# A change to a kernel

A Trainium2 kernel in Tile for eight cores. Each change is traced through the code before it is run; then its result is given, and at the end why.

## The inputs

From the reference program:

~~~python
kernel_name = 'mk_seq_preln_d1_jaxref_r4_3f6865'
~~~

The reference program's inputs, by name, type and shape, before any split over the cores:

~~~text
L0_attn_x: bfloat16 [8, 1024, 256]
L0_attn_Wq: bfloat16 [256, 256]
L0_attn_bq: bfloat16 [256]
L0_attn_Wk: bfloat16 [256, 256]
L0_attn_bk: bfloat16 [256]
L0_attn_Wv: bfloat16 [256, 256]
L0_attn_bv: bfloat16 [256]
L0_attn_Wo: bfloat16 [256, 256]
L0_attn_bo: bfloat16 [256]
L0_attn_dp_w1: bfloat16 [256, 128]
L0_attn_dp_b1: bfloat16 [128]
L0_attn_ln_g: bfloat16 [128]
L0_attn_ln_b: bfloat16 [128]
L0_attn_dp_w2: bfloat16 [128, 1]
L0_attn_dp_b2: bfloat16 [1]
L0_attn_g_w1: bfloat16 [1, 16]
L0_attn_g_b1: bfloat16 [16]
L0_attn_g_w2: bfloat16 [16, 1]
L0_attn_g_b2: bfloat16 [1]
L0_ffn_gate_w: bfloat16 [8, 256]
L0_ffn_gate_bias: bfloat16 [8]
L0_ffn_w1: bfloat16 [8, 128, 256]
L0_ffn_w2: bfloat16 [8, 256, 128]
L0_ffn_w3: bfloat16 [8, 128, 256]
L0_ffn_shared_gate_w: bfloat16 [256, 256]
L0_ffn_shared_up_w: bfloat16 [256, 256]
L0_ffn_shared_down_w: bfloat16 [256, 256]
~~~

## The kernel

This version passes the check below.

~~~python
import concourse.bass as bass
import concourse.tile as tile
from concourse import mybir
from concourse.kernels.custom_comms.mesh import tile_mesh_allgather_device
from concourse.masks import make_identity
BF = mybir.dt.bfloat16
HF = mybir.dt.float16
F32 = mybir.dt.float32
ACTF = mybir.ActivationFunctionType
ALU = mybir.AluOpType
AX = mybir.AxisListType
S = 1024
E = 256
NB = 8
H = 16
EPS = 1e-5
SHIFT = 24.0
GROUPS = [list(range(8))]
def input_shard_spec():
    w = ("core_a", "core_b", "hbm")
    return {
        "L0_attn_x": (w, None, None),
        "L0_ffn_w1": (w, None, None),
        "L0_ffn_w2": (w, None, None),
        "L0_ffn_w3": (w, None, None),
        "L0_ffn_shared_gate_w": (w, None),
        "L0_ffn_shared_up_w": (w, None),
        "L0_ffn_shared_down_w": (w, None),
    }
CHUNKS = [(0, 2), (2, 2), (4, 2), (6, 1), (7, 1)]
LAG = 2
def kernel(tc, ins, outs):
    nc = tc.nc
    out = outs[0]
    a = {k[len("L0_attn_"):]: v[:] for k, v in ins.items() if k.startswith("L0_attn_")}
    f = {k[len("L0_ffn_"):]: v[:] for k, v in ins.items() if k.startswith("L0_ffn_")}
    V, G, A, T = nc.vector, nc.gpsimd, nc.scalar, nc.tensor
    with (
        tc.sbuf_pool(name="const", bufs=1) as cp,
        tc.sbuf_pool(name="big", bufs=1) as bp,
        tc.sbuf_pool(name="work", bufs=2) as wp,
        tc.sbuf_pool(name="pp", bufs=18) as ppool,
        tc.tile_pool(name="dr", bufs=2, space=bass.MemoryType.DRAM) as drp,
        tc.psum_pool(name="ps_s", bufs=2) as ps_s,
        tc.psum_pool(name="ps_o", bufs=1) as ps_o,
        tc.psum_pool(name="ps_f", bufs=2) as ps_f,
        tc.psum_pool(name="ps_a", bufs=1) as ps_a,
    ):
        def pf(shape, dt=F32):
            return ps_f.tile(shape, dt, name="pf", tag="pf")
        def pa(shape, dt=F32):
            return ps_a.tile(shape, dt, name="pa", tag="pa")
        x_sb = bp.tile([128, NB, E], BF, name="x_sb")
        xr = a["x"][0].rearrange("(b p) e -> p b e", p=128)
        def load(eng, name, shape, src):
            t = cp.tile(shape, BF, name=name)
            eng.dma_start(out=t[:], in_=src)
            return t
        def bcast(eng, name, n, src):
            t = cp.tile([128, n], BF, name=name)
            eng.dma_start(out=t[:], in_=src.partition_broadcast(128))
            return t
        SY, AC = nc.sync, nc.scalar
        SY.dma_start(out=x_sb[:, 0:2, :], in_=xr[:, 0:2, :])
        wk = load(AC, "wk", [128, 2, E], a["Wk"].rearrange("(k p) d -> p k d", p=128))
        bk = load(SY, "bk", [128, 2], a["bk"].rearrange("(c p) -> p c", p=128))
        wq = load(SY, "wq", [128, 2, E], a["Wq"].rearrange("(k p) d -> p k d", p=128))
        AC.dma_start(out=x_sb[:, 2:8, :], in_=xr[:, 2:8, :])
        bq = load(SY, "bq", [128, 2], a["bq"].rearrange("(c p) -> p c", p=128))
        wvh = cp.tile([128, 2, 384], BF, name="wvh")
        AC.dma_start(out=wvh[:, :, 256:384], in_=a["dp_w1"].rearrange("(k p) d -> p k d", p=128))
        SY.dma_start(out=wvh[:, :, 0:256], in_=a["Wv"].rearrange("(k p) d -> p k d", p=128))
        bvh = cp.tile([128, 384], BF, name="bvh")
        AC.dma_start(out=bvh[:, 256:384], in_=a["dp_b1"].partition_broadcast(128))
        SY.dma_start(out=bvh[:, 0:256], in_=a["bv"].partition_broadcast(128))
        w1n = load(SY, "w1n", [128, E], f["w1"][0])
        w3n = load(SY, "w3n", [128, E], f["w3"][0])
        w2n = load(SY, "w2n", [128, 2, 128], f["w2"][0].rearrange("(j p) f -> p j f", p=128))
        shn = cp.tile([96, E], BF, name="shn")
        for i, n_ in enumerate(("shared_gate_w", "shared_up_w", "shared_down_w")):
            SY.dma_start(out=shn[32 * i:32 * i + 32, :], in_=f[n_])
        gv = cp.tile([128, 3], BF, name="gv")
        SY.dma_start(out=gv[:, 0:1], in_=a["ln_g"].rearrange("(p o) -> p o", o=1))
        SY.dma_start(out=gv[:, 1:2], in_=a["ln_b"].rearrange("(p o) -> p o", o=1))
        SY.dma_start(out=gv[:, 2:3], in_=a["dp_w2"])
        dpb2 = bcast(SY, "dpb2", 1, a["dp_b2"])
        gw1 = bcast(SY, "gw1", 16, a["g_w1"].rearrange("o h -> (o h)"))
        gb1 = bcast(SY, "gb1", 16, a["g_b1"])
        gw2 = bcast(SY, "gw2", 16, a["g_w2"].rearrange("h o -> (h o)"))
        gb2 = bcast(SY, "gb2", 1, a["g_b2"])
        wo = load(SY, "wo", [128, 2, E], a["Wo"].rearrange("(k p) d -> p k d", p=128))
        bo = bcast(SY, "bo", E, a["bo"])
        gbias = bcast(SY, "gbias", 8, f["gate_bias"])
        gwn = load(SY, "gwn", [8, E], f["gate_w"])
        mhalf = cp.tile([128, 8], F32, name="mhalf")
        G.memset(mhalf[:], -0.5)
        ident = cp.tile([128, 128], BF, name="ident")
        make_identity(nc, ident[:])
        identh = cp.tile([128, 128], HF, name="identh")
        G.tensor_copy(identh[:], ident[:])
        nshift = cp.tile([128, 1], F32, name="nshift")
        G.memset(nshift[:], -SHIFT)
        hm8 = cp.tile([128, 8], HF, name="hm8")
        G.memset(hm8[:], 1.0)
        G.affine_select(out=hm8[:], in_=hm8[:], pattern=[[-16, 8]], compare_op=ALU.is_ge, fill=0.0, base=0, channel_multiplier=1)
        G.affine_select(out=hm8[:], in_=hm8[:], pattern=[[16, 8]], compare_op=ALU.is_ge, fill=0.0, base=15, channel_multiplier=-1)
        hm = cp.tile([128, 8, 256], HF, name="hm")
        bkf = cp.tile([128, 2], F32, name="bkf")
        gvf = cp.tile([128, 2], F32, name="gvf")
        def rstd_of(var, n, name):
            r = wp.tile([128, n], F32, name=name)
            ve = wp.tile([128, n], F32, name=name + "e")
            V.tensor_scalar(ve[:], var, EPS, None, ALU.add)
            G.tensor_tensor(r[:], ve[:], mhalf[:, 0:n], ALU.pow)
            return r
        xnT = bp.tile([128, 2, S], HF, name="xnT")
        kT = bp.tile([128, 2, S], HF, name="kT")
        qm = [bp.tile([128, 8, S], HF, name=f"qm{c}") for c in range(2)]
        def ln_stats(u0, nu):
            nb = 2 * nu
            mv = wp.tile([128, nb, 2], F32, name=f"mv{nu}", bufs=1)
            sts = []
            for bi in range(nb):
                st = wp.tile([128, 6], F32, name="st", bufs=6)
                V.bn_stats(out=st[:], in_=x_sb[:, 2 * u0 + bi, :])
                sts.append(st)
            for bi in range(nb):
                V.bn_aggr(out=mv[:, bi, :], in_=sts[bi][:])
            return mv, rstd_of(mv[:, :, 1], nb, f"rs{nu}")
        def ln_norm(u, mv, rs, i0):
            xn = wp.tile([128, 2, E], HF, name="xn", bufs=3)
            for bi in range(2):
                i = i0 + bi
                V.tensor_scalar(xn[:, bi, :], x_sb[:, 2 * u + bi, :], mv[:, i, 0:1], rs[:, i:i + 1], ALU.subtract, ALU.mult)
            pt = pf([128, 2, 256], HF)
            for j in range(2):
                for bi in range(2):
                    T.transpose(pt[:, j, bi * 128:(bi + 1) * 128], xn[:, bi, j * 128:(j + 1) * 128], identh[:])
            return pt
        def ln_evict(u, pt, on_act):
            dst = xnT[:, :, u * 256:(u + 1) * 256]
            if on_act:
                A.copy(dst, pt[:])
            else:
                V.tensor_copy(dst, pt[:])
        def qk_unit(u, on_act):
            t0 = u * 256
            for w, bias, is_k in ((wk, bk, True), (wq, bq, False)):
                p = pf([128, 2, 256], F32)
                for c in range(2):
                    for k in range(2):
                        T.matmul(p[:, c, :], w[:, k, c * 128:(c + 1) * 128], xnT[:, k, t0:t0 + 256], start=(k == 0), stop=(k == 1))
                if is_k and on_act:
                    for c in range(2):
                        A.activation(kT[:, c, t0:t0 + 256], p[:, c, :], ACTF.Identity, bias=bkf[:, c:c + 1])
                elif is_k:
                    V.tensor_tensor(kT[:, :, t0:t0 + 256], p[:], bias[:, :, None].to_broadcast([128, 2, 256]), ALU.add)
                else:
                    q = wp.tile([128, 2, 256], HF, name="q")
                    V.tensor_tensor(q[:], p[:], bias[:, :, None].to_broadcast([128, 2, 256]), ALU.add)
                    for c in range(2):
                        V.tensor_tensor(qm[c][:, :, t0:t0 + 256], q[:, c, None, :].to_broadcast([128, 8, 256]), hm[:], ALU.mult)
        vp = bp.tile([128, NB, H, 17], HF, name="vp")
        gate = bp.tile([128, NB], F32, name="gate")
        hv = bp.tile([128, NB, 384], HF, name="hv")
        mvh = bp.tile([128, NB, 2], F32, name="mvh")
        def vh_block(b):
            p = pf([128, 384], F32)
            for k in range(2):
                T.matmul(p[:], xnT[:, k, b * 128:(b + 1) * 128], wvh[:, k, :], start=(k == 0), stop=(k == 1))
            V.tensor_tensor(hv[:, b, :], p[:], bvh[:], ALU.add)
        def h_stats(b):
            st = wp.tile([128, 6], F32, name="sth", bufs=4)
            V.bn_stats(out=st[:], in_=hv[:, b, 256:384])
            V.bn_aggr(out=mvh[:, b, :], in_=st[:])
        def gate_path(fill1, fill2):
            r = rstd_of(mvh[:, :, 1], 8, "rh")
            fill1()
            pt = pa([128, NB, 128], HF)
            for b in range(NB):
                hn = wp.tile([128, 128], HF, name="hn", bufs=3)
                V.tensor_scalar(hn[:], hv[:, b, 256:384], mvh[:, b, 0:1], r[:, b:b + 1], ALU.subtract, ALU.mult)
                T.transpose(pt[:, b, :], hn[:], identh[:])
            hg = wp.tile([128, NB, 128], HF, name="hg", bufs=1)
            A.activation(hg[:], pt[:], ACTF.Gelu, scale=gvf[:, 0:1], bias=gvf[:, 1:2])
            fill2()
            pd = pf([128, NB], F32)
            for b in range(NB):
                T.matmul(pd[:, b:b + 1], hg[:, b, :], gv[:, 2:3], start=True, stop=True)
            dr = wp.tile([128, NB], F32, name="dr", bufs=1)
            V.tensor_scalar(dr[:], pd[:], dpb2[:, 0:1], None, ALU.add)
            g1 = wp.tile([128, NB, 16], F32, name="g1", bufs=1)
            V.tensor_tensor(g1[:], dr[:, :, None].to_broadcast([128, NB, 16]), gw1[:, None, :].to_broadcast([128, NB, 16]), ALU.mult)
            V.tensor_tensor(g1[:], g1[:], gb1[:, None, :].to_broadcast([128, NB, 16]), ALU.add)
            g2 = wp.tile([128, NB, 16], F32, name="g2", bufs=1)
            A.activation(g2[:], g1[:], ACTF.Gelu)
            V.tensor_tensor(g2[:], g2[:], gw2[:, None, :].to_broadcast([128, NB, 16]), ALU.mult)
            g3 = wp.tile([128, NB], F32, name="g3", bufs=1)
            V.tensor_reduce(g3[:], g2[:], AX.X, ALU.add)
            V.tensor_scalar(g3[:], g3[:], gb2[:, 0:1], None, ALU.add)
            A.activation(gate[:], g3[:], ACTF.Tanh)
            for b in range(4):
                V.tensor_scalar(vp[:, b, :, 0:16], hv[:, b, 0:256].rearrange("p (h d) -> p h d", d=16), gate[:, b:b + 1], None, ALU.mult)
            for b in range(4, 8):
                G.tensor_tensor(vp[:, b, :, 0:16], hv[:, b, 0:256].rearrange("p (h d) -> p h d", d=16),
                                gate[:, b:b + 1, None].to_broadcast([128, 16, 16]), ALU.mult)
        wmine = bp.tile([128, 960], BF, name="wmine")
        wall = bp.tile([128, 8, 960], BF, name="wall")
        gwT = bp.tile([128, 2, 8], BF, name="gwT")
        thr8 = cp.tile([128, 8, 8], F32, name="thr8")
        sel = cp.tile([8, 8, 128], HF, name="sel")
        def late_consts():
            G.memset(thr8[:], 0.0)
            G.affine_select(out=thr8[:], in_=thr8[:], pattern=[[-1, 8], [1, 8]], compare_op=ALU.is_ge, fill=-1e-37, base=0, channel_multiplier=0)
            G.memset(sel[:], 1.0)
            G.affine_select(out=sel[:], in_=sel[:], pattern=[[-1, 8], [0, 128]], compare_op=ALU.is_equal, fill=0.0, base=0, channel_multiplier=1)
        wsh = bp.tile([128, 2, 2, 256], BF, name="wsh")
        def weight_prep():
            p = pa([128, 960], BF)
            for i, s_ in enumerate([w1n[:, 0:128], w1n[:, 128:256], w3n[:, 0:128], w3n[:, 128:256], w2n[:, 0, :], w2n[:, 1, :]]):
                T.transpose(p[:, i * 128:(i + 1) * 128], s_, ident[:])
            for j in range(2):
                T.transpose(p[:, 768 + j * 96:768 + (j + 1) * 96], shn[:, j * 128:(j + 1) * 128], ident[0:96, 0:96])
            A.copy(wmine[:], p[:])
            tile_mesh_allgather_device(tc, wall[:], wmine[:], "R p f -> S p R f", replica_groups=GROUPS)
        def weight_tail():
            for j in range(2):
                for i in range(2):
                    o = 768 + j * 96 + i * 32
                    G.tensor_copy(wsh[:, i, j, :].rearrange("p (r f) -> p r f", f=32), wall[:, :, o:o + 32])
            p2 = pa([128, 2, 8], BF)
            for j in range(2):
                T.transpose(p2[:, j, :], gwn[:, j * 128:(j + 1) * 128], ident[0:8, 0:8])
            V.tensor_copy(gwT[:], p2[:])
        def up_w(e, which, j):
            if e < 8:
                o = which * 256 + j * 128
                return wall[:, e, o:o + 128]
            k = e - 8
            return wsh[:, which, j, k * 128:(k + 1) * 128]
        def down_w(e):
            if e < 8:
                return wall[:, e, 512:768]
            o = 768 + (e - 8) * 96 + 64
            return wall[:, :, o:o + 32]
        x2 = bp.tile([128, NB, E], F32, name="x2")
        oT = bp.tile([128, 2, S], HF, name="oT")
        fin = bp.tile([128, NB, E], BF, name="fin")
        def tiles_of(ci):
            qb0, nqb = CHUNKS[ci]
            for c in range(2):
                for kb in range(qb0 + nqb):
                    skip = max(0, kb - qb0)
                    w = (nqb - skip) * 128
                    per = 1024 // w
                    for h0 in range(0, 8, per):
                        yield (ci, c, kb, skip, w, list(range(h0, h0 + per)))
        def qk_exp(t):
            ci, c, kb, skip, w, hs = t
            qb0, nqb = CHUNKS[ci]
            qs = (qb0 + skip) * 128
            n = len(hs)
            s = ps_s.tile([128, n, w], F32, name="s", tag="s")
            per = 512 // w
            for h0 in range(0, n, per):
                T.matmul(s[:, h0:h0 + per, :], kT[:, c, kb * 128:(kb + 1) * 128],
                         qm[c][:, hs[h0]:hs[h0] + per, qs:qs + w], start=True, stop=True)
            p = ppool.tile([128, n, w], BF, name="p", tag="p")
            A.activation(p[:], s[:], ACTF.Exp, bias=nshift[:], scale=0.25)
            if kb >= qb0:
                G.affine_select(out=p[:, :, 0:128], in_=p[:, :, 0:128], pattern=[[0, n], [1, 128]],
                                compare_op=ALU.is_ge, fill=0.0, base=0, channel_multiplier=-1)
            return p
        obs = {}
        def pv(t, p):
            ci, c, kb, skip, w, hs = t
            qb0, nqb = CHUNKS[ci]
            first = (ci, c) not in obs
            if first:
                obs[(ci, c)] = ps_o.tile([128, nqb, 8, 17], F32, name="ob", tag="ob")
            ob = obs[(ci, c)]
            for hi, h in enumerate(hs):
                for qi in range(nqb - skip):
                    qb = qi + skip
                    T.matmul(ob[:, qb, h, :], p[:, hi, qi * 128:(qi + 1) * 128], vp[:, kb, c * 8 + h, :],
                             start=first, stop=(kb == qb0 + qb), skip_group_check=True)
                    first = False
            if kb == qb0 + nqb - 1 and hs[-1] == 7:
                rc = wp.tile([128, nqb, 8], F32, name="rc")
                V.reciprocal(rc[:], ob[:, :, :, 16])
                on = wp.tile([128, nqb, 8, 16], HF, name="on")
                V.tensor_tensor(on[:], ob[:, :, :, 0:16], rc[:, :, :, None].to_broadcast([128, nqb, 8, 16]), ALU.mult)
                pt = pa([128, nqb * 128], HF)
                for qb in range(nqb):
                    T.transpose(pt[:, qb * 128:(qb + 1) * 128], on[:, qb].rearrange("p h d -> p (h d)"), identh[:])
                V.tensor_copy(oT[:, c, qb0 * 128:(qb0 + nqb) * 128], pt[:])
                return c == 1
            return False
        def post(ci):
            qb0, nqb = CHUNKS[ci]
            n = nqb * 128
            tail = ci == len(CHUNKS) - 1
            mv = wp.tile([128, nqb, 2], F32, name="mv2")
            for qb in range(nqb):
                b = qb0 + qb
                p = pa([128, E], F32)
                for c in range(2):
                    T.matmul(p[:], oT[:, c, b * 128:(b + 1) * 128], wo[:, c, :], start=(c == 0), stop=(c == 1))
                V.tensor_tensor(x2[:, b, :], p[:], x2[:, b, :], ALU.add)
                st = wp.tile([128, 6], F32, name="st2", bufs=4)
                V.bn_stats(out=st[:], in_=x2[:, b, :])
                V.bn_aggr(out=mv[:, qb, :], in_=st[:])
                yield
            rs = rstd_of(mv[:, :, 1], nqb, "rs2")
            yn = wp.tile([128, nqb, E], HF, name="yn")
            for qb in range(nqb):
                V.tensor_scalar(yn[:, qb, :], x2[:, qb0 + qb, :], mv[:, qb, 0:1], rs[:, qb:qb + 1], ALU.subtract, ALU.mult)
            pt = pa([128, 2, n], HF)
            for j in range(2):
                for qb in range(nqb):
                    T.transpose(pt[:, j, qb * 128:(qb + 1) * 128], yn[:, qb, j * 128:(j + 1) * 128], identh[:])
            yT = wp.tile([128, 2, n], HF, name="yT")
            V.tensor_copy(yT[:], pt[:])
            yield
            pl = pa([128, nqb, 8], F32)
            for qb in range(nqb):
                for j in range(2):
                    T.matmul(pl[:, qb, :], yT[:, j, qb * 128:(qb + 1) * 128], gwT[:, j, :], start=(j == 0), stop=(j == 1))
            sg = wp.tile([128, nqb, 8], F32, name="sg")
            A.activation(sg[:], pl[:], ACTF.Tanh, scale=0.5)
            V.tensor_scalar(sg[:], sg[:], 0.5, 0.5, ALU.mult, ALU.add)
            sc = wp.tile([128, nqb, 8], F32, name="sc")
            V.tensor_tensor(sc[:], sg[:], gbias[:, None, :].to_broadcast([128, nqb, 8]), ALU.add)
            sc4 = sc[:].rearrange("p b (g k) -> p b g k", k=2)
            gs = wp.tile([128, nqb, 4], F32, name="gs")
            V.tensor_tensor(gs[:], sc4[:, :, :, 0], sc4[:, :, :, 1], ALU.add)
            def rank(v, m, nm):
                d = wp.tile([128, nqb, m, m], F32, name=nm + "d")
                V.tensor_tensor(d[:], v[:, :, None, :].to_broadcast([128, nqb, m, m]), v[:, :, :, None].to_broadcast([128, nqb, m, m]), ALU.subtract)
                V.tensor_tensor(d[:], d[:], thr8[:, None, 0:m, 0:m].to_broadcast([128, nqb, m, m]), ALU.is_gt)
                r = wp.tile([128, nqb, m], F32, name=nm + "r")
                V.tensor_reduce(r[:], d[:], AX.X, ALU.add)
                return r
            gr = rank(gs[:], 4, "gr")
            yield
            tmp = wp.tile([128, nqb, 4, 2], F32, name="tmpv")
            V.scalar_tensor_tensor(tmp[:], gr[:, :, :, None].to_broadcast([128, nqb, 4, 2]), 1.5, sc4, ALU.is_lt, ALU.mult)
            er = rank(tmp[:].rearrange("p b g k -> p b (g k)"), 8, "er")
            yield
            ws = wp.tile([128, nqb, 8], F32, name="ws")
            V.scalar_tensor_tensor(ws[:], er[:], 1.5, sg[:], ALU.is_lt, ALU.mult)
            den = wp.tile([128, nqb], F32, name="den")
            V.tensor_reduce(den[:], ws[:], AX.X, ALU.add)
            V.tensor_scalar(den[:], den[:], 1e-20, None, ALU.add)
            V.reciprocal(den[:], den[:])
            ew = wp.tile([128, nqb, 8], HF, name="ew")
            V.scalar_tensor_tensor(ew[:], ws[:], 1.25, den[:, :, None].to_broadcast([128, nqb, 8]), ALU.mult, ALU.mult)
            pe = pa([8, n], HF)
            for qb in range(nqb):
                T.transpose(pe[:, qb * 128:(qb + 1) * 128], ew[:, qb, :], identh[:])
            ewT = wp.tile([8, n], HF, name="ewT")
            V.tensor_copy(ewT[:], pe[:])
            if not tail:
                ewd = drp.tile([8, n], HF, name="ewd")
                SY.dma_start(out=ewd[:], in_=ewT[:])
                ewb = wp.tile([128, 8, n], HF, name="ewb")
                SY.dma_start(out=ewb[:], in_=ewd[:].rearrange("e t -> (e t)").partition_broadcast(128).rearrange("p (e t) -> p e t", e=8))
            yield
            u = wp.tile([128, 10, n], BF, name="u")
            if tail:
                groups = [(8, 2), (0, 4), (4, 4)]
            else:
                g = 256 // n
                groups = [(e0, g) for e0 in [8, 9][::g] + list(range(0, 8, g))]
            for e0, g in groups:
                if tail:
                    pp_ = ps_s.tile([128, 2, g, n], F32, name="s", tag="s")
                else:
                    pp_ = pf([128, 2, g, n], F32)
                for ee in range(g):
                    for which in range(2):
                        for j in range(2):
                            T.matmul(pp_[:, which, ee, :], up_w(e0 + ee, which, j), yT[:, j, :], start=(j == 0), stop=(j == 1))
                th = wp.tile([128, g, n], HF, name="tht" if tail else "th", tag="tht" if tail else "th", bufs=2 if tail else 3)
                A.activation(th[:], pp_[:, 0], ACTF.Tanh, scale=0.5)
                v1 = wp.tile([128, g, n], F32, name="v1t" if tail else "v1", tag="v1t" if tail else "v1", bufs=2 if tail else 4)
                V.scalar_tensor_tensor(v1[:], th[:], 1.0, pp_[:, 0], ALU.add, ALU.mult)
                if e0 >= 8:
                    V.scalar_tensor_tensor(u[:, e0:e0 + g, :], v1[:], 0.5, pp_[:, 1], ALU.mult, ALU.mult)
                else:
                    V.tensor_tensor(v1[:], v1[:], pp_[:, 1], ALU.mult)
                    if tail:
                        eb = pf([128, g, n], F32)
                        for ee in range(g):
                            T.matmul(eb[:, ee, :], sel[:, e0 + ee, :], ewT[:], start=True, stop=True)
                        V.tensor_tensor(u[:, e0:e0 + g, :], v1[:], eb[:], ALU.mult)
                    else:
                        G.tensor_tensor(u[:, e0:e0 + g, :], v1[:], ewb[:, e0:e0 + g, :], ALU.mult)
                yield
            py = pa([128, nqb, E], F32) if tail else pf([128, nqb, E], F32)
            for qb in range(nqb):
                for k in [8, 9] + list(range(8)):
                    T.matmul(py[:, qb, :], u[:, k, qb * 128:(qb + 1) * 128], down_w(k), start=(k == 8), stop=(k == 7))
            V.tensor_tensor(fin[:, qb0:qb0 + nqb, :], py[:], x2[:, qb0:qb0 + nqb, :], ALU.add)
            yield
            every = wp.tile([128, 8, nqb * E], BF, name="every", bufs=2)
            mine = fin[:, qb0:qb0 + nqb, :].rearrange("p b e -> p (b e)")
            tile_mesh_allgather_device(tc, every[:], mine, "R p f -> S p R f", replica_groups=GROUPS)
            for qb in range(nqb):
                t0 = (qb0 + qb) * 128
                SY.dma_start(out=out[:, t0:t0 + 128, :].rearrange("r p e -> p r e"),
                             in_=every[:, :, qb * E:(qb + 1) * E])
            yield
        V.tensor_copy(bkf[:], bk[:])
        PRO = {mybir.EngineType.DVE, mybir.EngineType.Pool}
        aux = []
        pend = []
        def pull(k):
            while k > 0 and aux:
                try:
                    next(aux[0])
                    k -= 1
                except StopIteration:
                    aux.pop(0)
        def flush(limit):
            while len(pend) > limit:
                t, p = pend.pop(0)
                if pv(t, p):
                    aux.append(post(t[0]))
        with tc.manual_schedule(engines=PRO):
            mv0, rs0 = ln_stats(0, 1)
            V.tensor_copy(bkf[:], bk[:])
            V.tensor_copy(hm[:], hm8[:, :, None].to_broadcast([128, 8, 256]))
            pt0 = ln_norm(0, mv0, rs0, 0)
            ln_evict(0, pt0, True)
            G.memset(vp[:, :, :, 16:17], 1.0)
            mv3, rs3 = ln_stats(1, 3)
            qk_unit(0, True)
            pt1 = ln_norm(1, mv3, rs3, 0)
            for t in tiles_of(0):
                pend.append((t, qk_exp(t)))
            ln_evict(1, pt1, False)
            weight_prep()
            pt2 = ln_norm(2, mv3, rs3, 2)
            qk_unit(1, False)
            ln_evict(2, pt2, False)
            pt3 = ln_norm(3, mv3, rs3, 4)
            ln_evict(3, pt3, False)
            for b in range(NB):
                vh_block(b)
                if b > 0:
                    h_stats(b - 1)
            h_stats(NB - 1)
            V.tensor_copy(gvf[:], gv[:, 0:2])
            gate_path(lambda: qk_unit(2, False), lambda: qk_unit(3, False))
            weight_tail()
            late_consts()
            for b in range(NB):
                G.tensor_tensor(x2[:, b, :], x_sb[:, b, :], bo[:], ALU.add)
        steps = [2 + 5 + 10 + 4, 21, 21, 14]
        for ci in range(1, len(CHUNKS)):
            ts = list(tiles_of(ci))
            rate = steps[ci - 1] / (len(ts) - 5)
            acc = 0.0
            for t in ts:
                pend.append((t, qk_exp(t)))
                flush(LAG)
                acc += rate
                pull(int(acc))
                acc -= int(acc)
        flush(0)
        pull(10 ** 6)
~~~

## The check

Each version is built for the chip and then run in the instruction-level simulator with its race detector on. The run must end, and the outputs must be finite and agree with the reference within bounds. A version can fail by a data race, a semaphore race, a deadlock, NaN or inf, wrong values, a read of memory that it has not written, or a refusal by the build. The simulator fills memory that was never written with NaN and refuses most reads of bytes that still belong to an earlier tile. Tile gives a tile its slot at its first write; tiles of one tag take their slots in the order in which the code first writes them, while other ready work may be reordered; a deadlock over slots is found when the kernel is built.

## Change 1, to the kernel above

~~~diff
--- before.py
+++ after.py
@@ -39,7 +39,7 @@
         tc.sbuf_pool(name="const", bufs=1) as cp,
         tc.sbuf_pool(name="big", bufs=1) as bp,
         tc.sbuf_pool(name="work", bufs=2) as wp,
-        tc.sbuf_pool(name="pp", bufs=18) as ppool,
+        tc.sbuf_pool(name="pp", bufs=19) as ppool,
         tc.tile_pool(name="dr", bufs=2, space=bass.MemoryType.DRAM) as drp,
         tc.psum_pool(name="ps_s", bufs=2) as ps_s,
         tc.psum_pool(name="ps_o", bufs=1) as ps_o,
@@ -89,24 +89,28 @@
         gw2 = bcast(SY, "gw2", 16, a["g_w2"].rearrange("h o -> (h o)"))
         gb2 = bcast(SY, "gb2", 1, a["g_b2"])
         wo = load(SY, "wo", [128, 2, E], a["Wo"].rearrange("(k p) d -> p k d", p=128))
-        bo = bcast(SY, "bo", E, a["bo"])
+        bo = load(SY, "bo", [1, E], a["bo"].rearrange("(o e) -> o e", o=1))
         gbias = bcast(SY, "gbias", 8, f["gate_bias"])
         gwn = load(SY, "gwn", [8, E], f["gate_w"])
         mhalf = cp.tile([128, 8], F32, name="mhalf")
-        G.memset(mhalf[:], -0.5)
         ident = cp.tile([128, 128], BF, name="ident")
-        make_identity(nc, ident[:])
         identh = cp.tile([128, 128], HF, name="identh")
-        G.tensor_copy(identh[:], ident[:])
         nshift = cp.tile([128, 1], F32, name="nshift")
-        G.memset(nshift[:], -SHIFT)
         hm8 = cp.tile([128, 8], HF, name="hm8")
-        G.memset(hm8[:], 1.0)
-        G.affine_select(out=hm8[:], in_=hm8[:], pattern=[[-16, 8]], compare_op=ALU.is_ge, fill=0.0, base=0, channel_multiplier=1)
-        G.affine_select(out=hm8[:], in_=hm8[:], pattern=[[16, 8]], compare_op=ALU.is_ge, fill=0.0, base=15, channel_multiplier=-1)
         hm = cp.tile([128, 8, 256], HF, name="hm")
+        ones = cp.tile([1, 128], BF, name="ones")
         bkf = cp.tile([128, 2], F32, name="bkf")
         gvf = cp.tile([128, 2], F32, name="gvf")
+        def consts():
+            G.memset(mhalf[:], -0.5)
+            G.memset(nshift[:], -SHIFT)
+            G.memset(ones[:], 1.0)
+            G.memset(hm8[:], 1.0)
+            G.affine_select(out=hm8[:], in_=hm8[:], pattern=[[-16, 8]], compare_op=ALU.is_ge, fill=0.0, base=0, channel_multiplier=1)
+            G.affine_select(out=hm8[:], in_=hm8[:], pattern=[[16, 8]], compare_op=ALU.is_ge, fill=0.0, base=15, channel_multiplier=-1)
+            make_identity(nc, ident[:])
+            V.tensor_copy(identh[:], ident[:])
+            V.tensor_copy(hm[:], hm8[:, :, None].to_broadcast([128, 8, 256]))
         def rstd_of(var, n, name):
             r = wp.tile([128, n], F32, name=name)
             ve = wp.tile([128, n], F32, name=name + "e")
@@ -143,23 +147,21 @@
                 A.copy(dst, pt[:])
             else:
                 V.tensor_copy(dst, pt[:])
-        def qk_unit(u, on_act):
-            t0 = u * 256
-            for w, bias, is_k in ((wk, bk, True), (wq, bq, False)):
-                p = pf([128, 2, 256], F32)
-                for c in range(2):
-                    for k in range(2):
-                        T.matmul(p[:, c, :], w[:, k, c * 128:(c + 1) * 128], xnT[:, k, t0:t0 + 256], start=(k == 0), stop=(k == 1))
-                if is_k and on_act:
-                    for c in range(2):
-                        A.activation(kT[:, c, t0:t0 + 256], p[:, c, :], ACTF.Identity, bias=bkf[:, c:c + 1])
-                elif is_k:
-                    V.tensor_tensor(kT[:, :, t0:t0 + 256], p[:], bias[:, :, None].to_broadcast([128, 2, 256]), ALU.add)
-                else:
-                    q = wp.tile([128, 2, 256], HF, name="q")
-                    V.tensor_tensor(q[:], p[:], bias[:, :, None].to_broadcast([128, 2, 256]), ALU.add)
-                    for c in range(2):
-                        V.tensor_tensor(qm[c][:, :, t0:t0 + 256], q[:, c, None, :].to_broadcast([128, 8, 256]), hm[:], ALU.mult)
+        def qk_mm(u, w):
+            p = pf([128, 2, 256], F32)
+            for c in range(2):
+                for k in range(2):
+                    T.matmul(p[:, c, :], w[:, k, c * 128:(c + 1) * 128], xnT[:, k, u * 256:(u + 1) * 256], start=(k == 0), stop=(k == 1))
+            return p
+        def k_evict(u, p):
+            for c in range(2):
+                A.activation(kT[:, c, u * 256:(u + 1) * 256], p[:, c, :], ACTF.Identity, bias=bkf[:, c:c + 1])
+        def q_evict(u, p):
+            q = wp.tile([128, 2, 256], HF, name="q", bufs=3)
+            V.tensor_tensor(q[:], p[:], bq[:, :, None].to_broadcast([128, 2, 256]), ALU.add)
+            return q
+        def q_mask(u, q, c, eng):
+            eng.tensor_tensor(qm[c][:, :, u * 256:(u + 1) * 256], q[:, c, None, :].to_broadcast([128, 8, 256]), hm[:], ALU.mult)
         vp = bp.tile([128, NB, H, 17], HF, name="vp")
         gate = bp.tile([128, NB], F32, name="gate")
         hv = bp.tile([128, NB, 384], HF, name="hv")
@@ -173,9 +175,10 @@
             st = wp.tile([128, 6], F32, name="sth", bufs=4)
             V.bn_stats(out=st[:], in_=hv[:, b, 256:384])
             V.bn_aggr(out=mvh[:, b, :], in_=st[:])
-        def gate_path(fill1, fill2):
-            r = rstd_of(mvh[:, :, 1], 8, "rh")
-            fill1()
+        def gate_a():
+            return rstd_of(mvh[:, :, 1], 8, "rh")
+        def gate_b(r):
+            V.tensor_copy(gvf[:], gv[:, 0:2])
             pt = pa([128, NB, 128], HF)
             for b in range(NB):
                 hn = wp.tile([128, 128], HF, name="hn", bufs=3)
@@ -183,8 +186,9 @@
                 T.transpose(pt[:, b, :], hn[:], identh[:])
             hg = wp.tile([128, NB, 128], HF, name="hg", bufs=1)
             A.activation(hg[:], pt[:], ACTF.Gelu, scale=gvf[:, 0:1], bias=gvf[:, 1:2])
-            fill2()
-            pd = pf([128, NB], F32)
+            return hg
+        def gate_c(hg):
+            pd = pa([128, NB], F32)
             for b in range(NB):
                 T.matmul(pd[:, b:b + 1], hg[:, b, :], gv[:, 2:3], start=True, stop=True)
             dr = wp.tile([128, NB], F32, name="dr", bufs=1)
@@ -221,6 +225,8 @@
                 T.transpose(p[:, i * 128:(i + 1) * 128], s_, ident[:])
             for j in range(2):
                 T.transpose(p[:, 768 + j * 96:768 + (j + 1) * 96], shn[:, j * 128:(j + 1) * 128], ident[0:96, 0:96])
+            return p
+        def weight_send(p):
             A.copy(wmine[:], p[:])
             tile_mesh_allgather_device(tc, wall[:], wmine[:], "R p f -> S p R f", replica_groups=GROUPS)
         def weight_tail():
@@ -304,9 +310,10 @@
             for qb in range(nqb):
                 b = qb0 + qb
                 p = pa([128, E], F32)
+                T.matmul(p[:], ones[:], bo[:], start=True, stop=False)
                 for c in range(2):
-                    T.matmul(p[:], oT[:, c, b * 128:(b + 1) * 128], wo[:, c, :], start=(c == 0), stop=(c == 1))
-                V.tensor_tensor(x2[:, b, :], p[:], x2[:, b, :], ALU.add)
+                    T.matmul(p[:], oT[:, c, b * 128:(b + 1) * 128], wo[:, c, :], start=False, stop=(c == 1))
+                V.tensor_tensor(x2[:, b, :], p[:], x_sb[:, b, :], ALU.add)
                 st = wp.tile([128, 6], F32, name="st2", bufs=4)
                 V.bn_stats(out=st[:], in_=x2[:, b, :])
                 V.bn_aggr(out=mv[:, qb, :], in_=st[:])
@@ -412,7 +419,7 @@
                              in_=every[:, :, qb * E:(qb + 1) * E])
             yield
         V.tensor_copy(bkf[:], bk[:])
-        PRO = {mybir.EngineType.DVE, mybir.EngineType.Pool}
+        PRO = {mybir.EngineType.DVE, mybir.EngineType.Pool, mybir.EngineType.Activation, mybir.EngineType.PE}
         aux = []
         pend = []
         def pull(k):
@@ -427,40 +434,82 @@
                 t, p = pend.pop(0)
                 if pv(t, p):
                     aux.append(post(t[0]))
+        early = [t for ci in range(2) for t in tiles_of(ci)][:18]
+        def ex(k=1):
+            for _ in range(k):
+                if early:
+                    t = early.pop(0)
+                    pend.append((t, qk_exp(t)))
         with tc.manual_schedule(engines=PRO):
+            consts()
             mv0, rs0 = ln_stats(0, 1)
             V.tensor_copy(bkf[:], bk[:])
-            V.tensor_copy(hm[:], hm8[:, :, None].to_broadcast([128, 8, 256]))
             pt0 = ln_norm(0, mv0, rs0, 0)
             ln_evict(0, pt0, True)
+            mvs = {1: ln_stats(1, 1)}
+            pk = qk_mm(0, wk)
+            k_evict(0, pk)
+            pq = qk_mm(0, wq)
+            q = q_evict(0, pq)
+            q_mask(0, q, 0, V)
+            pt1 = ln_norm(1, *mvs[1], 0)
+            ex(1)
+            q_mask(0, q, 1, V)
             G.memset(vp[:, :, :, 16:17], 1.0)
-            mv3, rs3 = ln_stats(1, 3)
-            qk_unit(0, True)
-            pt1 = ln_norm(1, mv3, rs3, 0)
-            for t in tiles_of(0):
-                pend.append((t, qk_exp(t)))
             ln_evict(1, pt1, False)
-            weight_prep()
-            pt2 = ln_norm(2, mv3, rs3, 2)
-            qk_unit(1, False)
+            wp_ = weight_prep()
+            ex(1)
+            pk = qk_mm(1, wk)
+            k_evict(1, pk)
+            ex(1)
+            weight_send(wp_)
+            pq = qk_mm(1, wq)
+            q = q_evict(1, pq)
+            ex(1)
+            q_mask(1, q, 0, V)
+            mvs[2] = ln_stats(2, 1)
+            q_mask(1, q, 1, V)
+            mvs[3] = ln_stats(3, 1)
+            pt2 = ln_norm(2, *mvs[2], 0)
+            ex(1)
+            pt3 = ln_norm(3, *mvs[3], 0)
+            ex(1)
             ln_evict(2, pt2, False)
-            pt3 = ln_norm(3, mv3, rs3, 4)
             ln_evict(3, pt3, False)
             for b in range(NB):
                 vh_block(b)
                 if b > 0:
                     h_stats(b - 1)
+                ex(1)
             h_stats(NB - 1)
-            V.tensor_copy(gvf[:], gv[:, 0:2])
-            gate_path(lambda: qk_unit(2, False), lambda: qk_unit(3, False))
+            r = gate_a()
+            pk = qk_mm(2, wk)
+            k_evict(2, pk)
+            pq = qk_mm(2, wq)
+            q2 = q_evict(2, pq)
+            q_mask(2, q2, 0, V)
+            hg = gate_b(r)
+            ex(2)
+            pk = qk_mm(3, wk)
+            k_evict(3, pk)
+            pq = qk_mm(3, wq)
+            q3 = q_evict(3, pq)
+            q_mask(3, q3, 0, V)
+            gate_c(hg)
+            ex(2)
+            q_mask(2, q2, 1, G)
             weight_tail()
             late_consts()
-            for b in range(NB):
-                G.tensor_tensor(x2[:, b, :], x_sb[:, b, :], bo[:], ALU.add)
+            q_mask(3, q3, 1, G)
         steps = [2 + 5 + 10 + 4, 21, 21, 14]
         for ci in range(1, len(CHUNKS)):
             ts = list(tiles_of(ci))
-            rate = steps[ci - 1] / (len(ts) - 5)
+            if ci == 1:
+                ts = ts[12:]
+                while len(pend) > 6:
+                    flush(len(pend) - 1)
+                    pull(1)
+            rate = steps[ci - 1] / max(len(ts) - 5, 2)
             acc = 0.0
             for t in ts:
                 pend.append((t, qk_exp(t)))
~~~

### Trace

1. The hunks, in order.
   - `pp` goes from 18 to 19 slots.
   - `bo` becomes a [1, 256] row.
   - The constants move into `consts()`, with a new `ones` [1,128] BF. `identh` and `hm` are now written on V.
   - `qk_unit` splits into `qk_mm`, `k_evict`, `q_evict` (tag `q`, `bufs=3`) and `q_mask`.
   - `gate_path` splits into `gate_a`, `gate_b`, `gate_c`; `pd` moves from tag `pf` to `pa`.
   - `weight_prep` returns its PSUM tile and `weight_send` evicts it.
   - `post` adds bo by a K=1 matmul and reads `x_sb`.
   - `PRO` gains Activation and PE.
   - `early`/`ex` place 18 score tiles in the prologue. `ln_stats` is called four times with `nu=1`, not once with 1 and once with 3.
   - Chunk 1 starts from `ts[12:]`.

2. Space. Does a 19th `p` slot fit? Bytes per partition, rounded to 32:
   - const: about 16,064.
   - big: 91,392, of which `qm` is 32,768 and `wall` 15,360.
   - `pp`: 19 × 2,048 = 38,912.
   - work: about 66,016, of which `every` is 16,384, `u` 10,240, `ewb` 8,192, `v1`+`v1t` 8,192, `xn` and `q` 3,072 each.
   - The sum is 212,384. The Trainium skill's SBUF page gives about 208 KiB usable, about 212,800 bytes. It fits by about 450 bytes. Any SBUF inside the all-gather helper is not printed, so nothing is concluded from it.

3. Constants. Is any read before its write? `consts()` is the first call in the block and writes `mhalf`, `nshift`, `ones`, `hm8`, `ident`, then `identh` and `hm`. The readers outside `consts()` (`rstd_of`, `ln_norm`, `q_mask`, `qk_exp`, `weight_prep`, `gate_b`, `weight_tail`, `pv`, `post`) all come later in the text, and Tile adds the semaphores. Closed.

4. `early`. `tiles_of(0)`: per c, kb 0 gives w=256 and two tiles, kb 1 gives w=128 and one, so 6 in all. `tiles_of(1)`: per c, kb 0, 1, 2 give two each and kb 3 gives one, so 14. The cut takes 6 + 12 = 18. The `ex` calls are 6 single, 8 in the `vh_block` loop and 2 + 2: 18. `ts[12:]` leaves c=1, kb 2 (second half) and kb 3. None is lost or repeated, and 18 pending tiles fit 19 slots.

5. Data of the early tiles. Tile 1 (c=0, kb 0) needs `kT` unit 0 and `qm[0]` columns 0:256, both written by `k_evict(0, pk)` and `q_mask(0, q, 0, V)` before the first `ex(1)`. Tile 4 (c=1) is the fourth `ex`, after `q_mask(0, q, 1, V)`. Tile 7 (chunk 1, c=0) is in the `vh_block` loop at b=0, after `k_evict(1, pk)` and `q_mask(1, q, 0, V)`. Tile 14 (c=1) follows `q_mask(1, q, 1, V)`. Every read has an earlier writer.

6. `post`. `T.matmul(p[:], ones[:], bo[:], start=True, stop=False)` has K=1, both operands BF in SBUF at partition 0, output [128, 256] F32 in one bank. The two later matmuls have `start=False` and cover the same columns. The Trainium skill's PSUM page says the first-flagged matmul clears and overwrites and the later ones add where the bit is set. So p = bo + oT·wo, and adding `x_sb` restores the old sum. Closed.

7. PSUM slots with PE and ACT in written order. Can a first write in `pf` (2 slots) need a reader that is written later? Sequence: pt0, pk0, pq0, pt1, pk1, pq1, pt2, pt3, eight of `vh_block`, pk2, pq2, pk3, pq3. pq0 takes pt0's slot after `ln_evict(0, ...)`. pt1 takes pk0's after `k_evict`. pt2 and pt3 take pk1's and pq1's, both evicted earlier. The first `vh_block` follows `ln_evict(2, ...)` and `ln_evict(3, ...)`. `pa` (1 slot): the `weight_prep` tile is read by `weight_send`, then come gate_b's pt, read by `hg`, then `pd`, read by `dr`, then p2. Each reader precedes the next first write. Closed.

8. `q` with 3 slots: q3 takes q0's slot, whose last reader `q_mask(0, q, 1, V)` is far earlier. q2 stays held until `q_mask(2, q2, 1, G)`, and with q1, q2, q3 in three slots nothing waits on it.

9. The statistics tiles. `ln_stats` is not changed: `mv = wp.tile([128, nb, 2], F32, name=f"mv{nu}", bufs=1)`. The base calls it once with nu=1 and once with nu=3, so `mv1` and `mv3` were each one tile. Now all four calls use nu=1, so four tiles share one slot of `mv1`. Do the readers come before each next write?
   - Unit 0: `ln_norm(0, mv0, rs0, 0)` is before `ln_stats(1, 1)`. Good.
   - Unit 1: `ln_norm(1, *mvs[1], 0)` is before `ln_stats(2, 1)`. Good.
   - Units 2 and 3: the text has `mvs[2] = ln_stats(2, 1)`, `q_mask(1, q, 1, V)`, `mvs[3] = ln_stats(3, 1)`, and only then `pt2 = ln_norm(2, *mvs[2], 0)`.

10. Following that. Unit 3's first write to its tile is `V.bn_aggr(out=mv[:, bi, :], in_=sts[bi][:])` with bi=0. It needs the single `mv1` slot, held by unit 2's tile until its last reader is done. Those readers are `V.tensor_scalar(xn[:, bi, :], ..., mv[:, i, 0:1], rs[:, i:i + 1], ...)` in `ln_norm(2, ...)`, also on V. Could the scheduler move them ahead? `PRO` contains `EngineType.DVE` and the block is `tc.manual_schedule(engines=PRO)`, so V keeps the written order. The `bn_aggr` stands in front of the reader that would free its slot: a cycle on one queue.

11. Does something else give a second slot? `bufs=1` is explicit and overrides the pool's 2. If the tag came from the variable name `mv` instead, these four calls would still share it. `rs1` and `rs1e` take the pool's 2 slots, so units 2 and 3 both fit there. Only `mv` is caught.

12. Weighing. Steps 3 to 8 close; step 2 is tight but closes on the printed tiles. Step 10 is certain on every schedule that keeps DVE in written order: unit 3's `mv1` tile waits for a release that only a later DVE instruction can give. A slot cycle is found while the kernel is being built, before any value is computed. The forecast is a deadlock on the slot of `mv1`.

Verdict before the run: it deadlocks (chance of passing: 4 in 100).

### Result

The version deadlocked.

~~~text
concourse.bass_interp.DeadlockException: Deadlock detected!
Tile mv1_336 (needed by I-341, InstBNStatsAggregate from kernel.py::132) is waiting for a slot of tag 'mv1' (without tag= or offset=, a tile's tag is its name) of pool 'work' (bufs=1); all of that tag's slots are held by mv1_324.
If the tiles on a line above must be live at the same time, raise bufs= for their tag or give some of them another tag.
Core 0, ins I-342, InstBNStatsAggregate from kernel.py::132 deadlocked waiting for instruction I-341, InstBNStatsAggregate from kernel.py::132 to start in instruction I-342
Core 0, ins I-345, InstTensorScalarPtr from kernel.py::117 deadlocked waiting for instruction I-342, InstBNStatsAggregate from kernel.py::132 to complete in instruction I-345
Core 0, ins I-345, InstTensorScalarPtr from kernel.py::117 deadlocked waiting for instruction I-341, InstBNStatsAggregate from kernel.py::132 to complete in instruction I-345
Core 0, ins I-346, InstTensorTensor from kernel.py::118 deadlocked waiting for instruction I-345, InstTensorScalarPtr from kernel.py::117 to complete in instruction I-346
Core 0, ins I-348, InstTensorScalarPtr from kernel.py::138 deadlocked waiting for instruction I-345, InstTensorScalarPtr from kernel.py::117 to start in instruction I-348
Core 0, ins I-349, InstTensorScalarPtr from kernel.py::138 deadlocked waiting for instruction I-348, InstTensorScalarPtr from kernel.py::138 to start in instruction I-349
Core 0, ins I-351, InstMatmult from kernel.py::142 deadlocked waiting for instruction I-348, InstTensorScalarPtr from kernel.py::138 to complete in instruction I-351
Core 0, ins I-352, InstMatmult from kernel.py::142 deadlocked waiting for instruction I-349, InstTensorScalarPtr from kernel.py::138 to complete in instruction I-352
Core 0, ins I-352, InstMatmult from kernel.py::142 deadlocked waiting for instruction I-351, InstMatmult from kernel.py::142 to start in instruction I-352
Core 0, ins I-353, InstMatmult from kernels/tile_o
~~~

## Trying a fix

Steps 9 and 10 found this: `mv1_336`, needed by I-341, is unit 3's tile, and `mv1_324` is unit 2's, held for the readers I-348 and I-349. Two live tiles need two slots; `bufs=2` keeps the change's order of statistics.

~~~diff
--- before.py
+++ after.py
@@ -123,5 +123,5 @@
         def ln_stats(u0, nu):
             nb = 2 * nu
-            mv = wp.tile([128, nb, 2], F32, name=f"mv{nu}", bufs=1)
+            mv = wp.tile([128, nb, 2], F32, name=f"mv{nu}", bufs=2)
             sts = []
             for bi in range(nb):
~~~

Unit 2 takes unit 0's slot and unit 3 takes unit 1's, both read out by earlier `ln_norm` calls, so no `bn_aggr` waits for a later DVE instruction. The second slot adds 32 bytes to the 212,384 of step 2, still below about 212,800. The remaining risk is a fault hidden so far, in the helper's unprinted space or in the newly fixed PE and ACT order; the printed slots of `pf`, `pa`, `q` and `p` close. Chance of passing: 88 in 100.

The patched version passed the check.

The run confirms that two slots of `mv1` suffice and that the check finds no second fault. It does not separate the hunks, so `bufs=2` is tested only together with the rest of the change, and the patched version was not run on a chip. The patch cures the fault and gives up nothing of the change; unit 3's statistics still precede `ln_norm(2, ...)`.

## Why change 1 failed

A tile's first write waits until a slot of its tag is free, and a reader that stands behind that write on the same engine, kept in written order, cannot free it. The slot rule comes from the message, the written order from `manual_schedule`. Before the change, one call with `nu=1` and one with `nu=3` gave `mv1` and `mv3` a single tile each, so `bufs=1` was enough.

On a chip. The build stops while the instructions are being ordered, so no program exists and nothing reaches a chip.

The trace in hindsight. The forecast was right, by the right cause; steps 9 and 10 decided it, and they hold.

One remark in step 1 misleads: it says that `identh` and `hm` are "now written on V", but only `identh` changed engine, since the passing kernel already wrote `hm` with `V.tensor_copy`. Nothing in the forecast turns on it.

Step 2's space sum leaves out whatever the unprinted all-gather helper takes; the patched version, with one more `mv1` slot, shows that the space suffices. That version also keeps the PSUM order, the `early` split and the K=1 bias matmul, so those closings hold under the check.

To carry over. When a change replaces one call of a tile-making helper by several, recount the live tiles per name against an explicit `bufs`, and see whether the reader that frees a slot stands behind the waiting write on an engine kept in written order.
